# A change to a kernel

A Trainium2 kernel in raw Bass. Each change is traced through the code before it is run; then its result is given, and at the end why.

## The inputs

From the reference program:

~~~python
kernel_name = 'mk_decoder_postln_d2_seqx_r4_038e91'
~~~

The reference program's inputs, by name, type and shape:

~~~text
x: float32 [32, 256, 256]
ctx_1024: float32 [32, 77, 256]
mask_BxS2_ik0: int32 [32, 77]
L0_attn_Wq: float32 [256, 256]
L0_attn_bq: float32 [256]
L0_attn_Wk: float32 [256, 256]
L0_attn_bk: float32 [256]
L0_attn_Wv: float32 [256, 256]
L0_attn_bv: float32 [256]
L0_attn_Wo: float32 [256, 256]
L0_attn_bo: float32 [256]
L0_xattn_w_q: float32 [256, 256]
L0_xattn_w_kv: float32 [256, 512]
L0_xattn_w_proj: float32 [256, 256]
L0_xattn_b_proj: float32 [256]
L0_xattn_g_x: float32 [256]
L0_xattn_b_x: float32 [256]
L0_xattn_g_kv: float32 [256]
L0_xattn_b_kv: float32 [256]
L0_ffn_attn_mask: bool [1024, 1024]
L0_ffn_Wg: float32 [256, 16]
L0_ffn_Wq: float32 [16, 256, 64]
L0_ffn_bq: float32 [16, 64]
L0_ffn_Wkv: float32 [16, 256, 128]
L0_ffn_bkv: float32 [16, 128]
L0_ffn_Wo: float32 [16, 64, 256]
L0_ffn_bo: float32 [256]
L0_ffn_ln_g: float32 [256]
L0_ffn_ln_b: float32 [256]
L1_attn_g: float32 [256]
L1_attn_W_in: float32 [1024, 256]
L1_attn_W_out: float32 [256, 512]
L1_attn_conv_w: float32 [512, 4]
L1_attn_conv_b: float32 [512]
L1_attn_W_x: float32 [33, 512]
L1_attn_W_dt: float32 [512, 1]
L1_attn_b_dt: float32 [512]
L1_attn_A_log: float32 [512, 16]
L1_attn_D: float32 [512]
L1_xattn_Wq: float32 [256, 256]
L1_xattn_bq: float32 [256]
L1_xattn_Wk: float32 [256, 256]
L1_xattn_bk: float32 [256]
L1_xattn_Wv: float32 [256, 256]
L1_xattn_bv: float32 [256]
L1_xattn_Wo: float32 [256, 256]
L1_xattn_bo: float32 [256]
L1_ffn_w_gate: float32 [1024, 256]
L1_ffn_w_up: float32 [1024, 256]
L1_ffn_w_down: float32 [256, 1024]
~~~

## The kernel

This version passes the check below. Parts that the changes do not touch are left out, as marked.

~~~python
import concourse.bass as bass
from concourse import mybir
from contextlib import ExitStack
fp32 = mybir.dt.float32
bf16 = mybir.dt.bfloat16
i32 = mybir.dt.int32
ALU = mybir.AluOpType
ACT = mybir.ActivationFunctionType
AX = mybir.AxisListType
P = 128
B = 32
S = 256
D = 256
T = S // P
C = D // P
H = 16
DH = D // H
CTX = 77
PAIRS = B // 2
LN_EPS = 1e-5
class Stage:
# ... lines 22 to 29 left out
    def sb(self, name, shape, dt=fp32):
        return self.ctx.enter_context(self.nc.sbuf_tensor(f"{self.name}_{name}", shape, dt))
    def ps(self, name, shape, dt=fp32):
        return self.ctx.enter_context(self.nc.psum_tensor(f"{self.name}_{name}", shape, dt))
    def sem(self, name):
        return self.nc.alloc_semaphore(name=f"{self.name}_{name}")
    def block(self):
        return self.ctx.enter_context(self.nc.Block())
class Chain:
    def __init__(self, eng, sem, per_turn):
        self.eng, self.sem, self.per_turn, self.done, self.turn = eng, sem, per_turn, 0, None
    def begin(self, turn):
        assert self.turn is None
        self.base, self.turn, self.n = self.done, turn, 0
    def end(self, turns):
        assert self.n == self.per_turn, (self.n, self.per_turn)
        self.done, self.turn = self.base + turns * self.per_turn, None
    def mark(self, ins):
        ins.then_inc(self.sem, 1)
        if self.turn is None:
            self.done += 1
        else:
            self.n += 1
    def wait(self):
        if self.turn is None:
            self.eng.wait_ge(self.sem, self.done)
        else:
            self.eng.wait_ge(self.sem, self.turn * self.per_turn + (self.base + self.n))
    def __call__(self, ins):
        self.mark(ins)
        self.wait()
def in_turns(eng, step, turns, per, around, link=None):
# ... lines 62 to 77 left out
def batch_tiles(x, b):
    return x[b].rearrange("(t p) d -> p t d", p=P)
# ... lines 80 to 87 left out
        link(v.scalar_tensor_tensor(out=rest[:, :] if k == 1 else out[:, :], in0=parts[:, k, :],
                                    scalar=pick[:, k:k + 1], in1=rest[:, :], op0=ALU.mult, op1=ALU.add))
def linear_attention(nc, x_in, x_out, wqT, bq, wkvT, bkv, woT, bo, ident_d, blocks_d):
# ... lines 91 to 96 left out
    with Stage(nc, "la") as st:
        sb, ps, sem = st.sb, st.ps, st.sem
        ident = sb("ident", [P, P])
# ... lines 100 to 134 left out
        y_stored = [sem(f"y_stored{p}") for p in range(2)]
# ... lines 136 to 141 left out
        proj_made, res_added = sem("proj_made"), sem("res_added")
        var_ready, rstd_ready, y_ready = sem("var_ready"), sem("rstd_ready"), sem("y_ready")
        dve_chain, pool_chain = sem("dve_chain"), sem("pool_chain")
# ... lines 145 to 153 left out
        def _(sp):
# ... lines 155 to 160 left out
            def store(j, b):
                sp.wait_ge(y_ready, number(j, b) + 1)
                sp.dma_start(batch_tiles(x_out, number(j, b)), y[:, b % 2]).then_inc(y_stored[b % 2], 16)
# ... lines 164 to 288 left out
        def _(dve):
# ... lines 290 to 293 left out
            def residual(j, b):
# ... lines 295 to 298 left out
                dve.wait_ge(res_added, number(j, b) + 1)
# ... lines 300 to 306 left out
            def finish(j, b):
                p = b % 2
                dve.wait_ge(rstd_ready, number(j, b) + 1)
                dve.wait_ge(y_stored[p], 32 * j + 16 * (b // 2 + 1))
# ... lines 311 to 313 left out
                last.then_inc(y_ready, 1)
            def batch(this, before, two_back):
# ... lines 316 to 327 left out
                dve.tensor_tensor(kv_in[:, p], pK[:, :, :], bkv_r[:, :].unsqueeze(1).broadcast_to([P, T, 2 * D]),
                                  ALU.add).then_inc(kv_biased, 1)
# ... lines 330 to 332 left out
                dve.scalar_tensor_tensor(out=k[:, p], in0=ek[:, p], scalar=1.0, in1=rk[:, p],
                                         op0=ALU.min, op1=ALU.add).then_inc(qk_ready, 1)
# ... lines 335 to 344 left out
def cross_attention(nc, name, x_in, x_out, ctx_d, wq_d, wkv_d, wo_d, bo_d, ident_d, heads_d,
                    bq_d=None, bk_d=None, bv_d=None, mask_d=None, norms_d=None):
    normed, masked = norms_d is not None, mask_d is not None
# ... lines 348 to 353 stand in the diff
        head_of = sb("head_of", [P, HB])
        wq = sb("wq", [P, C, D])
# ... lines 356 to 368 left out
        fillr = sb("fillr", [P, 1])
# ... lines 370 to 375 left out
        cx = sb("cx", [CTX, 4, D])
        mask_i = sb("mask_i", [P, 4, CTX], i32)
        seen = sb("seen", [P, 4, CTX])
        fill_row = sb("fill_row", [P, 4, CTX], bf16)
# ... lines 380 to 386 left out
        cn = sb("cn", [CTX, 2, D])
        xT = sb("xT", [P, 2, C, S])
        cT = sb("cT", [P, 2, C, CTX])
# ... lines 390 to 403 stand in the diff
        mv = sb("mv", [P, 2, T, 2])
        veps = sb("veps", [P, 2, T])
        neg = sb("neg", [P, 2, T])
        rstd = sb("rstd", [P, 2, T])
# ... lines 408 to 414 stand in the diff
        c_loaded = [sem(f"c_loaded{b}") for b in range(4)]
        y_stored = [sem(f"y_stored{p}") for p in range(2)]
# ... lines 417 to 422 stand in the diff
        rec_head_ready = sem("rec_head_ready")
        p_ready, bias_added = sem("p_ready"), sem("bias_added")
        oT_made, oT_ready, proj_made, res_added = sem("oT_made"), sem("oT_ready"), sem("proj_made"), sem("res_added")
        var_ready, rstd_ready, y_ready = sem("var_ready"), sem("rstd_ready"), sem("y_ready")
        dve_chain, pool_chain = sem("dve_chain"), sem("pool_chain")
        bq4_ready, bv_turned, bv_copied, bv_made, bo_ready = sem("bq4_ready"), sem("bv_turned"), sem("bv_copied"), sem("bv_made"), sem("bo_ready")
        block = st.block()
        ctx_used = n_ready if normed else cT_made
        U = T * C
# ... lines 432 to 440 left out
        def batches(eng, batch, link=None):
# ... lines 442 to 444 left out
        def unit_number(j, b, u):
            return (4 * U) * j + (U * b + u)
        last_batch = (B // 4 - 1, 3)
        @block.sync
        def _(sp):
            for dst, src in loads:
# ... lines 451 to 478 stand in the diff
        def _(pe):
            def turn_x(j, b, before):
# ... lines 481 to 491 left out
            def turn_ctx(j, b):
                if not normed:
                    pe.wait_ge(c_loaded[b], 16 * j + 16)
# ... lines 495 to 517 left out
            def scores(j, b, u):
# ... lines 519 to 523 left out
                for h in range(2):
                    rows = slice(h * P // 2, (h + 1) * P // 2)
                    if masked:
                        pe.matmul(pS[u % 2][:, h, 0:HB * CTX], ones[rows, :],
                                  fill_row[rows, b, :].unsqueeze(1).broadcast_to([P // 2, HB, CTX]), start=True, stop=False)
                    last = pe.matmul(pS[u % 2][:, h, 0:HB * CTX], qT[rows, p, c, t * P:(t + 1) * P], kheads[rows, p, c, :],
                                     start=not masked, stop=True)
                last.then_inc(scores_made, 1)
            def turn(j, b, u):
                m = unit_number(j, b, u)
# ... lines 534 to 555 stand in the diff
                    pe.wait_ge(oT_ready, 2 * number(j, b) + 2)
                    if ahead is not None:
                        pe.wait_ge(q_copied, number(*ahead) + 1)
                for c in range(C):
                    last = pe.matmul(pG[0][:, t * D:(t + 1) * D], oT[:, b % 2, c, t * P:(t + 1) * P], wo[:, c, :],
# ... lines 561 to 606 left out
            pe.wait_ge(v_copied, 1)
# ... lines 608 to 613 left out
        def _(act):
# ... lines 615 to 632 left out
            def copy_k(j, b):
                act.wait_ge(kv_made, number(j, b) + 1)
                for f in range(C):
                    last = act.activation(kT[:, b % 2, f, :], pG[1][:, f * CTX:(f + 1) * CTX], ACT.Identity,
                                          **(dict(bias=bqk[:, 1, f:f + 1]) if bk_d is not None else {}))
# ... lines 638 to 646 stand in the diff
                act.wait_ge(low_ready, m + 3)
                if not (type(m) is int and m < 2):
                    act.wait_ge(p_ready, m - 1)
                act.activation(e[:, u % 2], low[:, u % 2], ACT.Exp).then_inc(e_ready, 1)
# ... lines 651 to 657 stand in the diff
                act.activation(oT[:, b % 2, c, :], pG[1 - c][:, 0:S], ACT.Copy).then_inc(oT_ready, 1)
            def batch(this, nxt, after, before, two_before):
# ... lines 660 to 685 left out
            def norm_apply(j, b):
# ... lines 687 to 690 left out
                act.activation(cn[:, p, :], cx[:, b, :], ACT.Identity, bias=n_shift[0:CTX, p, T:T + 1],
                               scale=n_rstd[0:CTX, p, T:T + 1]).then_inc(n_ready, 1)
            def finish(j, b):
                p = b % 2
                act.wait_ge(rstd_ready, number(j, b) + 1)
                act.wait_ge(y_stored[p], 32 * j + 16 * (b // 2 + 1))
                for t in range(T):
                    last = act.activation(y[:, p, t, :], r[:, p, t, :], ACT.Identity, bias=shift[:, p, t:t + 1], scale=rstd[:, p, t:t + 1])
                last.then_inc(y_ready, 1)
            act.wait_ge(w_loaded, 16 * len(loads))
            act.wait_ge(setup_done, 1)
            act.sem_inc(eT_copied, 2)
            if bq_d is not None:
                act.wait_ge(bv_turned, 1)
                act.activation(bvT[:, :, :].rearrange("p c q -> p (c q)"), pG[0][:, 0:D], ACT.Copy).then_inc(bv_copied, 1)
                act.activation(bq4[:, :], bqk[:, 0, :], ACT.Copy, scale=0.25).then_inc(bq4_ready, 1)
# ... lines 707 to 724 left out
        def _(pool):
            def norm_scale(j, b):
# ... lines 727 to 729 left out
                link(pool.tensor_tensor(n_veps[:, p], n_mv[:, p, :, 1], eps[:, :], ALU.add))
                link(pool.tensor_tensor(n_rstd[:, p], n_veps[:, p], minus_half[:, :], ALU.pow))
                pool.tensor_tensor(n_shift[:, p], n_neg[:, p], n_rstd[:, p], ALU.mult).then_inc(n_rstd_ready, 1)
            def divide(j, b, u):
                m = unit_number(j, b, u)
# ... lines 735 to 741 stand in the diff
                pool.wait_ge(k_copied, number(j, b) + 1)
                if masked:
                    link(pool.tensor_tensor(kT[:, p], kT[:, p], seen[:, b].unsqueeze(1).broadcast_to([P, C, CTX]), ALU.mult))
                for c in range(C):
                    last = pool.tensor_tensor(kheads[:, p, c, :].rearrange("p (h s) -> p h s", h=HB),
                                              kT[:, p, c, :].unsqueeze(1).broadcast_to([P, HB, CTX]),
                                              head_of[:, :].unsqueeze(2).broadcast_to([P, HB, CTX]), ALU.mult)
                last.then_inc(kheads_ready, 1)
            def add_bias(j, b):
                pool.wait_ge(n_ready if normed else xT_made, number(j, b) + 1)
                pool.tensor_tensor(x[:, b], x[:, b], bo[:, :].unsqueeze(1).broadcast_to([P, T, D]), ALU.add).then_inc(bias_added, 1)
# ... lines 753 to 788 left out
        def _(dve):
            def norm_stats(j, b):
                p = b % 2
# ... lines 792 to 802 stand in the diff
                dve.bn_aggr(n_mv[0:CTX, p, T, :], n_stats[0:CTX, p, T, :]).then_inc(n_var, 1)
            def unit(j, b, u):
                dve.wait_ge(scores_made, unit_number(j, b, u) + 1)
                s = pS[u % 2][:, :, 0:HB * CTX].rearrange("p g (h s) -> p g h s", h=HB)
                m = top[:, u % 2, :].rearrange("p (g h) -> p g h", g=2)
                link(dve.tensor_reduce(m, s, AX.X, ALU.max))
                dve.tensor_tensor(low[:, u % 2].rearrange("p (g h s) -> p g h s", g=2, h=HB), s,
                                  m.unsqueeze(3).broadcast_to([P, 2, HB, CTX]), ALU.subtract).then_inc(low_ready, 1)
# ... lines 811 to 832 left out
            def residual(j, b):
# ... lines 834 to 836 left out
                if not (type(j) is int and j == 0 and b < 2):
                    dve.wait_ge(y_ready, number(j, b) - 1)
                link(dve.tensor_tensor(r[:, p], pG[0][:, :].rearrange("p (t d) -> p t d", t=T), x[:, b], ALU.add))
                dve.sem_inc(res_added, 1)
            def moments(j, b):
# ... lines 842 to 844 left out
                link(last)
                dve.memset(spacer[:, :], 0.0)
# ... lines 847 to 858 stand in the diff
                split_in_three(link, fill, fill_rest, fill_parts, pick, fillr)
            dve.sem_inc(setup_done, 1)
            dve.sem_inc(low_ready, 2)
            if bv_d is not None:
                dve.wait_ge(bv_made, 1)
                dve.tensor_tensor(bo[:, :], bo[:, :], pG[0][:, D:2 * D], ALU.add).then_inc(bo_ready, 1)
# ... lines 865 to 873 left out
def expert_attention(nc, x_in, x_out, wg_d, wq_d, wkv_d, wo_d, bqkv_d, bo_d, ln_d, ident_d, iota_d, posmask_d,
# ... lines 875 to 886 left out
    with Stage(nc, "ea") as outer:
        ident = outer.sb("ident", [P, P])
# ... lines 889 to 902 left out
        c_loaded = outer.sem("c_loaded")
        halves = (slice(0, F), slice(F, P))
# ... lines 905 to 919 left out
        with Stage(nc, "route") as st:
            sb, ps, sem = st.sb, st.ps, st.sem
# ... lines 922 to 1075 left out
        with Stage(nc, "expert") as st:
            sb, ps, sem = st.sb, st.ps, st.sem
# ... lines 1078 to 1083 left out
            prob = sb("prob", [4, 2, S])
# ... lines 1085 to 1095 left out
            def of_expert(c, e):
                at = (c * E + e) * 2
# ... lines 1098 to 1104 left out
            def _(pe):
# ... lines 1106 to 1125 left out
                def spread(e):
# ... lines 1127 to 1226 left out
        with Stage(nc, "scatter") as st:
            sb, ps, sem = st.sb, st.ps, st.sem
# ... lines 1229 to 1245 left out
            y_stored = sem("y_stored")
            slots_ready, turn_made, turn_copied, y_made = sem("slots_ready"), sem("turn_made"), sem("turn_copied"), sem("y_made")
            res_added, biased, var_ready = sem("res_added"), sem("biased"), sem("var_ready")
            rstd_ready, shift_ready = sem("rstd_ready"), sem("shift_ready")
            z_ready, scaled, r2_added, y_ready = sem("z_ready"), sem("scaled"), sem("r2_added"), sem("y_ready")
            chain, pool_chain = sem("chain"), sem("pool_chain")
# ... lines 1252 to 1289 left out
            def _(act):
# ... lines 1291 to 1299 left out
                def normalise(out, src, n, which, ready):
                    for t in range(2):
                        at = 2 * which + t
# ... lines 1303 to 1344 left out
            def _(dve):
# ... lines 1346 to 1353 left out
                def first(k):
# ... lines 1355 to 1382 left out
def mamba(nc, x_in, x_out, ct_dram, g_d, win_d, wout_d, conv_d, wx_d, dtp_d, alog_d, ident_d):
    DI = wout_d.shape[0]
    IC = DI // P
    N = alog_d.shape[2]
    GB = 2
    NG = B // GB
    TT = GB * T
    GS = GB * S
# ... lines 1391 to 1394 left out
    with Stage(nc, "ma") as st:
        sb, ps, sem = st.sb, st.ps, st.sem
        ident = sb("ident", [P, P])
# ... lines 1398 to 1420 left out
        xc = sb("xc", [P, 2, IC, GS])
        sz = sb("sz", [P, 2, TT, DI])
        dt = sb("dt", [P, 2, IC, GS])
        b_t = sb("b_t", [P, 2, TT, N])
# ... lines 1425 to 1428 left out
        uT = sb("uT", [P, 2, TT, DI])
        bu = sb("bu", [P, 2, TT, DI])
# ... lines 1431 to 1435 left out
        ln1 = gT
# ... lines 1437 to 1442 left out
        py = ps("py", [P, TT, DI])
        pbu = [ps(f"pbu{k}", [P, GS]) for k in range(2)]
        pm = [ps(f"pm{k}", [P, GS]) for k in range(2)]
        w_loaded, x_loaded, xr_loaded, y_stored = sem("w_loaded"), sem("x_loaded"), sem("xr_loaded"), sem("y_stored")
        ct_stored = sem("ct_stored")
        c_loaded = [sem(f"c_loaded{k}") for k in range(4)]
# ... lines 1449 to 1453 left out
        w_ready, one_ready, ln_ready, rest_ready = sem("w_ready"), sem("one_ready"), sem("ln_ready"), sem("rest_ready")
        dt_ready, b_made, b_copied = sem("dt_ready"), sem("b_made"), sem("b_copied")
        u_ready, uT_made, uT_copied = sem("u_ready"), sem("uT_made"), sem("uT_copied")
        bu_ready, bu_turned = sem("bu_ready"), sem("bu_turned")
        dve_tile_ready, pool_tile_ready = sem("dve_tile_ready"), sem("pool_tile_ready")
        a_ready, scanned, multiplied = sem("a_ready"), sem("scanned"), sem("multiplied")
        summed, gated, yv_made, yv_copied, out_made = sem("summed"), sem("gated"), sem("yv_made"), sem("yv_copied"), sem("out_made")
        var_ready, rstd_ready, y_ready = sem("var_ready"), sem("rstd_ready"), sem("y_ready")
        act_chain, dve_chain, pool_chain = sem("act_chain"), sem("dve_chain"), sem("pool_chain")
        block = st.block()
        loads = [(ident[:, :], ident_d), (gain[:, :], g_d), (win[:, :, :], win_d.rearrange("(c p) f -> p c f", p=P)),
# ... lines 1465 to 1472 stand in the diff
            if link:
                link.turn = None
# ... lines 1475 to 1477 left out
            with eng.Fori(0, turns) as j:
# ... lines 1479 to 1487 left out
        def _(sp):
            def load_x(g):
                sp.dma_start(x[:, :, :], xf_in[g]).then_inc(x_loaded, 16)
            def load_xr(g):
                sp.dma_start(xr[:, :, :], xf_in[g]).then_inc(xr_loaded, 16)
            def load_c(g, par, s):
                if s == 0:
                    sp.wait_ge(ct_stored, 16 * g + 32)
                sp.dma_start(crep[:, s % 4], ct_dram[par, 1 + N + s, :].partition_broadcast(P)).then_inc(c_loaded[s % 4], 16)
# ... lines 1497 to 1499 left out
            def store_y(g, half):
                sp.wait_ge(y_ready, 2 * g + (half + 1))
                sp.dma_start(xf_out[g][:, 2 * half:2 * half + 2, :], y[:, 2 * half:2 * half + 2, :]).then_inc(y_stored, 16)
# ... lines 1503 to 1536 left out
        def _(pe):
# ... lines 1538 to 1591 left out
            def turn_state(g, s, c):
                if c == 0:
                    pe.wait_ge(bu_ready, N * g + (s + 1))
                    if s in DVE_TILES:
                        pe.wait_ge(dve_tile_ready, tiles_until(DVE_TILES, N) * g + tiles_until(DVE_TILES, s))
                    if s in POOL_TILES:
                        pe.wait_ge(pool_tile_ready, tiles_until(POOL_TILES, N) * g + tiles_until(POOL_TILES, s))
# ... lines 1599 to 1610 left out
            def add_skip(par, c):
                for t in range(TT):
                    pe.matmul(py[:, t, c * P:(c + 1) * P], xc[:, par, c, t * P:(t + 1) * P], skip[:, c, :],
                              start=False, stop=False)
# ... lines 1615 to 1626 left out
            def project_out(g, t, piece):
# ... lines 1628 to 1630 left out
                if t == 2 and piece == 0:
                    pe.wait_ge(y_ready, 2 * g + 1)
# ... lines 1633 to 1636 left out
                    last = pe.matmul(out, yv[:, c, t * P:(t + 1) * P], wout[:, c, :], start=False, stop=(c == IC - 1))
                if t % 2 == 1 and piece == 1:
# ... lines 1639 to 1649 stand in the diff
                for s in range(N):
                    for c in range(IC):
                        turn_state(g, s, c)
                        at = IC * s + c
                        if at < LAG and not first:
                            late = K - LAG + at
# ... lines 1656 to 1660 left out
                        if s == 0 and c >= 2 and prep:
                            turn_x(n, c - 2)
                        if 1 <= s < 1 + IC and c == 3 and prep:
                            for k in range(C):
                                project_x(n, s - 1, k)
                        if (s, c) in GATED and not first:
# ... lines 1667 to 1674 stand in the diff
                            spread_l(n)
                        if (s, c) == (9, 2) and prep:
                            turn_b(n)
                        if (s, c) in Z and prep:
                            project_z(n, *Z[s, c], first)
                        if (s, c) in U and prep:
                            turn_u(n, U[s, c])
# ... lines 1682 to 1699 left out
            pe.wait_ge(y_ready, 2 * NG - 2)
# ... lines 1701 to 1706 left out
        def _(act):
            link = Chain(act, act_chain, 0)
            def copy_z(n, par, t):
# ... lines 1710 to 1712 left out
                act.activation(sz[:, par, t, :], pm[1][:, :], ACT.Copy).then_inc(z_copied, 1)
# ... lines 1714 to 1717 left out
            def copy_xT(n, c):
                act.wait_ge(xT_made, 2 * n + (c + 1))
                act.activation(xnT[:, c, :], pm[c][:, :], ACT.Copy, scale=gain[:, c:c + 1]).then_inc(xT_copied, 1)
            def first_tap(n, par, f):
                act.wait_ge(in_made, IC * n + (f + 1))
                act.activation(xc[:, par, f, :], pm[0][:, :], ACT.Identity, bias=conv[:, f, 4:5], scale=conv[:, f, 3:4]).then_inc(tap_ready, 1)
            def silu_x(n, par):
                act.wait_ge(conv_done, IC * n + IC)
                act.activation(xc[:, par], xc[:, par], ACT.Silu).then_inc(silu_done, 1)
# ... lines 1727 to 1729 left out
            def copy_parameters(n):
                act.wait_ge(ct_made, n + 1)
                act.wait_ge(ct_stored, 16 * n + 16)
                act.activation(ct[0:2 * N + 1, :], pm[0][0:2 * N + 1, :], ACT.Copy).then_inc(ct_copied, 1)
            def copy_b(n, par):
                act.wait_ge(b_made, n + 1)
                act.activation(b_t[:, par], pm[0][:, :].rearrange("p (t k) -> p t k", t=TT)[:, :, 1:N + 1], ACT.Copy).then_inc(b_copied, 1)
# ... lines 1737 to 1748 left out
            def step_log(n, half):
                act.wait_ge(one_ready, 2 * n + (half + 1))
                act.activation(ln1[:, 2 * half:2 * half + 2, :], one_av[:, 2 * half:2 * half + 2, :], ACT.Ln).then_inc(ln_ready, 1)
            def copy_uT(n, par, c):
                act.wait_ge(uT_made, IC * n + (c + 1))
                act.activation(uT[:, par, :, c * P:(c + 1) * P], pm[0][:, :].rearrange("p (t d) -> p t d", t=TT),
                               ACT.Copy).then_inc(uT_copied, 1)
            def copy_gated(g, t):
                act.wait_ge(yv_made, TT * g + (t + 1))
                act.activation(yv[:, :, t * P:(t + 1) * P], pm[1][:, :].rearrange("p (c t) -> p c t", c=IC),
                               ACT.Copy).then_inc(yv_copied, 1)
            def scale_b(g, par, s):
# ... lines 1761 to 1764 left out
                for t in range(TT - DVE_TILES.get(s, 0) - POOL_TILES.get(s, 0)):
                    last = act.activation(bu[:, s % 2, t, :], uT[:, par, t, :], ACT.Copy, scale=b_t[:, par, t, s:s + 1])
                last.then_inc(bu_ready, 1)
            def decay(g, par, s):
                for c in range(IC):
                    if s == 0:
                        act.wait_ge(dt_ready, IC * g + (c + 1))
                    act.wait_ge(scanned, K * g + (IC * s + c + 1))
# ... lines 1773 to 1779 stand in the diff
                for s in range(N):
                    if s != 6:
                        decay(g, par, s)
                    if 2 <= s < 2 + IC and prep:
                        first_tap(n, np_, s - 2)
                    if s == 1 and prep:
# ... lines 1786 to 1854 left out
            groups(act, group, turns=NG // 2 - 2)
            for t in range(TT):
# ... lines 1857 to 1863 stand in the diff
                link.mark(pool.tensor_tensor(rms[:, :], ms[:, :], minus_half[:, :], ALU.pow))
            def rms_diagonal(n):
                link.wait()
                if not (type(n) is int and n == 0):
                    pool.wait_ge(xT_made, 2 * n)
                pool.tensor_tensor(rdiag[:, :, :], ident[:, :].unsqueeze(1).broadcast_to([P, TT, P]),
                                   rms[:, :].unsqueeze(2).broadcast_to([P, TT, P]), ALU.mult).then_inc(rdiag_ready, 1)
            def times_c(g, s, c):
                pool.wait_ge(scanned, K * g + (IC * s + c + 9))
                if c == 0:
                    pool.wait_ge(c_loaded[s % 4], (4 * 16) * g + 16 * (s // 4 + 1))
                pool.wait_ge(summed, K * g + (IC * s + c + 1))
                pool.tensor_tensor(ch[:, s % 2, c], h[:, s % 2, c], crep[:, s % 4, :], ALU.mult).then_inc(multiplied, 1)
            def scale_tile(g, par, s):
                pool.wait_ge(uT_copied, IC * g + IC)
                pool.wait_ge(b_copied, g + 1)
# ... lines 1880 to 1899 stand in the diff
                for s in range(N):
                    for c in range(IC):
                        times_c(g, s, c)
# ... lines 1903 to 1914 stand in the diff
            pool.memset(ones[:, :], 1.0)
            link(pool.memset(minus_half[:, :], -0.5))
            pool.wait_ge(w_loaded, 16 * len(loads))
            pool.sem_inc(multiplied, 2 * IC)
            pool.sem_inc(summed, 2 * IC)
# ... lines 1920 to 1927 stand in the diff
            for half in range(2):
                rstd_of(NG - 1, half)
        @block.vector
        def _(dve):
            link = Chain(dve, dve_chain, 2 * (2 + 2 * IC + 2))
# ... lines 1933 to 1945 left out
            def one_plus(n, half):
                k = slice(2 * half, 2 * half + 2)
                dve.wait_ge(w_ready, 2 * n + (half + 1))
                dve.tensor_scalar(one_av[:, k, :], av[:, k, :], 1.0, None, ALU.add).then_inc(one_ready, 1)
# ... lines 1950 to 1954 left out
                link.mark(last)
            def take_lost(n, c):
# ... lines 1957 to 1962 stand in the diff
                dve.wait_ge(bu_turned, K * g + (IC * s + c + 9))
                dve.tensor_tensor_scan(out=h[:, s % 2, c, :], data0=a[:, s % 2, c, :], data1=pbu[c % 2][:, :],
                                       initial=0.0, op0=ALU.mult, op1=ALU.add).then_inc(scanned, 1)
# ... lines 1966 to 1990 left out
            def finish(g, t):
                if t % 2 == 0:
                    dve.wait_ge(rstd_ready, 2 * g + (t // 2 + 1))
                    dve.wait_ge(y_stored, 32 * g + 16 * (t // 2 + 1))
                last = dve.tensor_scalar(y[:, t, :], pm[1][:, (t % 2) * D:(t % 2 + 1) * D], mv[:, t, 0:1], rstd[:, t:t + 1],
# ... lines 1996 to 2003 stand in the diff
                    for c in range(IC):
                        if not first and (s, c) in ((1, 2), (1, 3)):
                            for t in (2 * c - 4, 2 * c - 3):
                                gate(g - 1, 1 - par, t)
                        if 2 <= s < 2 + IC and c in (1, 2) and prep:
                            for k in ((1,), (2, 3))[c - 1]:
# ... lines 2010 to 2016 stand in the diff
                        if prep and (s, c) in ((9, 3), (10, 1)):
# ... lines 2018 to 2025 stand in the diff
            for p in range(2):
# ... lines 2027 to 2029 left out
            dve.tensor_scalar(twice[:, :], ident[:, :], 2.0, None, ALU.mult)
# ... lines 2031 to 2036 left out
            dve.sem_inc(setup_done, 1)
            dve.sem_inc(bu_turned, 2 * IC)
            dve.sem_inc(scanned, 8)
            dve.sem_inc(gated, TT)
# ... lines 2041 to 2045 left out
            for half in range(2):
# ... lines 2047 to 2052 stand in the diff
            for half in range(2):
                for t in (2 * half, 2 * half + 1):
# ... lines 2055 to 2058 left out
def bit_ffn(nc, x_in, x_out, wgu_d, wd_d, ident_d):
    I = wd_d.shape[0]
    IC = I // P
# ... lines 2062 to 2066 left out
    with Stage(nc, "ff") as st:
        sb, ps, sem = st.sb, st.ps, st.sem
        ident = sb("ident", [P, P])
# ... lines 2070 to 2109 left out
        y_stored = [sem(f"y_stored{p}") for p in range(2)]
# ... lines 2111 to 2114 left out
        down_made, res_added, var_ready, y_ready = sem("down_made"), sem("res_added"), sem("var_ready"), sem("y_ready")
        chain, pool_chain = sem("chain"), sem("pool_chain")
# ... lines 2117 to 2119 left out
        def tiles(eng, slot, link=None):
# ... lines 2121 to 2134 left out
        def _(sp):
# ... lines 2136 to 2143 left out
            def store(j, b):
                sp.wait_ge(y_ready, BT * j + (2 * (b + 1) + 4))
                sp.dma_start(batch_tiles(x_out, XB * j + b), y[:, b % 2]).then_inc(y_stored[b % 2], 16)
# ... lines 2147 to 2437 left out
~~~

## The check

Each version is built for the chip and then run in the instruction-level simulator with its race detector on. The run must end, and the outputs must be finite and agree with the reference within bounds. A version can fail by a data race, a semaphore race, a deadlock, NaN or inf, wrong values, a read of memory that it has not written, or a refusal by the build. The simulator fills memory that was never written with NaN and refuses most reads of bytes that still belong to an earlier tile.

## Change 1, to the kernel above

~~~diff
--- before.py
+++ after.py
@@ -348,6 +348,10 @@
     HC = H // C
     HB = HC // 2
     W = 2 * DH
+    BL = -(-HC * CTX // P)
+    spread = 16 * (HC + BL - 1)
+    cuts = sorted({h * CTX for h in range(HC)} | {k * P for k in range(1, BL)})
+    pieces = list(zip(cuts, cuts[1:] + [HC * CTX]))
     with Stage(nc, name) as st:
         sb, ps, sem = st.sb, st.ps, st.sem
         ident = sb("ident", [P, P])
@@ -390,14 +394,15 @@
         qT = sb("qT", [P, 2, C, S])
         kT = sb("kT", [P, 2, C, CTX])
         kheads = sb("kheads", [P, 2, C, HB * CTX])
-        v = sb("v", [CTX, 2, H, W])
+        v = sb("v", [CTX, 2, D])
+        v_blocks = sb("v_blocks", [P, 2, C, HB, 2, W])
         top = sb("top", [P, 2, HC])
         low = sb("low", [P, 2, HC * CTX])
         e = sb("e", [P, 2, HC * CTX])
         esum = sb("esum", [P, 2, HC])
         rec_head = sb("rec_head", [P, 4, HC])
-        prob = sb("prob", [P, 2, HC * CTX])
-        eT = sb("eT", [CTX, C, HC, T, P])
+        prob = sb("prob", [P, 2, BL * P])
+        eT = sb("eT", [P, C, BL, T, P])
         oT = sb("oT", [P, 2, C, S])
         r = sb("r", [P, 2, T, D])
         stats = sb("stats", [P, 2, T, 6])
@@ -408,7 +413,8 @@
         shift = sb("shift", [P, 2, T])
         y = sb("y", [P, 2, T, D])
         pS = [ps(f"pS{k}", [P, 2, 512]) for k in range(2)]
-        pE = [ps(f"pE{h}", [CTX, HB, P]) for h in range(2)]
+        pE = [ps(f"pE{h}", [P, 4, P]) for h in range(2)]
+        halves = [range(0, BL - BL // 2), range(BL - BL // 2, BL)]
         pG = [ps(f"pG{g}", [P, 512]) for g in range(2)]
         w_loaded, setup_done = sem("w_loaded"), sem("setup_done")
         x_loaded = [sem(f"x_loaded{b}") for b in range(4)]
@@ -417,6 +423,8 @@
         n_var, n_rstd_ready, n_ready = sem("n_var"), sem("n_rstd_ready"), sem("n_ready")
         xT_made, xT_copied, cT_made, cT_copied = sem("xT_made"), sem("xT_copied"), sem("cT_made"), sem("cT_copied")
         q_made, q_copied, kv_made, k_copied = sem("q_made"), sem("q_copied"), sem("kv_made"), sem("k_copied")
+        v_spread = [sem(f"v_spread{p}") for p in range(2)]
+        mask_loaded = [sem(f"mask_loaded{q}") for q in range(2)]
         v_copied, kheads_ready = sem("v_copied"), sem("kheads_ready")
         scores_made, low_ready = sem("scores_made"), sem("low_ready")
         e_ready, eT_made, eT_copied = sem("e_ready"), sem("eT_made"), sem("eT_copied")
@@ -451,28 +459,42 @@
                 sp.dma_start(dst, src).then_inc(w_loaded, 16)
             def load_x(b, at):
                 sp.dma_start(x[:, b], batch_tiles(x_in, at)).then_inc(x_loaded[b], 16)
-            def load_ctx(b, at):
-                sp.dma_start(cx[:, b], ctx_d[at]).then_inc(c_loaded[b], 16)
-                if masked:
-                    sp.dma_start(mask_i[:, b], mask_d[at].partition_broadcast(P)).then_inc(c_loaded[b], 16)
-            for b in range(4):
-                load_x(b, b)
-                load_ctx(b, b)
+            def load_ctx(n):
+                sp.dma_start(cx[:, n % 4], ctx_d[n]).then_inc(c_loaded[n % 4], 16)
+                if masked and n % 2 == 0:
+                    for k in range(2):
+                        sp.dma_start(mask_i[:, (n + k) % 4], mask_d[n + k].partition_broadcast(P)).then_inc(mask_loaded[n % 4 // 2], 16)
+            def store(n):
+                sp.wait_ge(y_ready, n + 1)
+                sp.dma_start(batch_tiles(x_out, n), y[:, n % 2]).then_inc(y_stored[n % 2], 16)
+            def spread_v(n):
+                p = n % 2
+                sp.wait_ge(v_copied, n + 1)
+                for lo, hi in pieces:
+                    h, k = lo // CTX, lo // P
+                    sp.dma_start(v_blocks[lo - k * P:hi - k * P, p, :, h // 2, k - h // 2, (h % 2) * DH:(h % 2 + 1) * DH],
+                                 v[lo - h * CTX:hi - h * CTX, p, :].rearrange("s (c h e) -> s c h e", c=C, h=HC)[:, :, h, :]
+                                 ).then_inc(v_spread[p], 16)
+            for n in range(4):
+                load_x(n, n)
+                load_ctx(n)
             for p in range(2):
                 sp.sem_inc(y_stored[p], 16)
-            def store(j, b):
-                p = b % 2
-                sp.wait_ge(y_ready, 4 * j + (b + 1))
-                sp.dma_start(batch_tiles(x_out, 4 * j + b), y[:, p]).then_inc(y_stored[p], 16)
-            with sp.Fori(0, B // 4 - 1) as j:
-                for b in range(4):
-                    sp.wait_ge(ctx_used, 4 * j + (b + 1))
-                    load_ctx(b, 4 * j + (b + 4))
-                    sp.wait_ge(res_added, 4 * j + (b + 1))
-                    load_x(b, 4 * j + (b + 4))
-                    store(j, b)
-            for b in range(4):
-                store(B // 4 - 1, b)
+            spread_v(0)
+            for n in range(B):
+                for ahead in ((4, 5) if n == 0 else (n + 5,)):
+                    if ahead < B:
+                        sp.wait_ge(ctx_used, ahead - 3)
+                        load_ctx(ahead)
+                if n >= 2:
+                    store(n - 2)
+                if n + 1 < B:
+                    spread_v(n + 1)
+                if n >= 1 and n + 3 < B:
+                    sp.wait_ge(res_added, n)
+                    load_x((n + 3) % 4, n + 3)
+            store(B - 2)
+            store(B - 1)
             for p in range(2):
                 sp.wait_ge(y_stored[p], 16 * (B // 2 + 1))
         @block.tensor
@@ -534,22 +556,22 @@
                 pe.wait_ge(p_ready, m + 1)
                 for h in range(2):
                     pe.wait_ge(eT_copied, 2 * m + (h + 1))
-                    for i in range(HB):
-                        at = (h * HB + i) * CTX
-                        last = pe.transpose(pE[h][:, i, :], prob[:, u % 2, at:at + CTX], ident[:, :])
+                    for i, k in enumerate(halves[h]):
+                        last = pe.transpose(pE[h][:, i, :], prob[:, u % 2, k * P:(k + 1) * P], ident[:, :])
                     last.then_inc(eT_made, 1)
             def values(j, b, c, nxt):
                 if c == 0:
                     pe.wait_ge(k_copied, number(*(nxt if nxt is not None else (j, b))) + 1)
                     pe.wait_ge(v_copied, number(*(nxt if nxt is not None else (j, b))) + 1)
+                    pe.wait_ge(v_spread[b % 2], spread * (2 * j) + spread * (b // 2 + 1))
                 elif not (type(j) is int and j == 0 and b == 0):
                     pe.wait_ge(res_added, number(j, b))
                 pe.wait_ge(eT_copied, 2 * unit_number(j, b, T * c + T) + 2)
                 out = pG[1 - c][:, 0:S]
-                for h in range(HC):
-                    at = (h // 2) * W
-                    last = pe.matmul(out[at:at + W, :], v[:, b % 2, c * HC + h, :], eT[:, c, h, :, :].rearrange("s t p -> s (t p)"),
-                                     start=(h % 2 == 0), stop=(h % 2 == 1))
+                for i in range(HB):
+                    for k in range(2):
+                        last = pe.matmul(out[i * W:(i + 1) * W, :], v_blocks[:, b % 2, c, i, k, :],
+                                         eT[:, c, i + k, :, :].rearrange("s t p -> s (t p)"), start=(k == 0), stop=(k == 1))
                 last.then_inc(oT_made, 1)
             def project_out(j, b, t, ahead):
                 if t == 0:
@@ -638,9 +660,9 @@
                 last.then_inc(k_copied, 1)
             def copy_v(j, b):
                 act.wait_ge(kv_made, number(j, b) + 1)
-                for half in range(2):
-                    last = act.activation(v[:, b % 2, :, :].rearrange("s (i k) w -> s i k w", k=2)[:, :, half, half * DH:(half + 1) * DH],
-                                          pG[1][0:CTX, D:2 * D].rearrange("s (i k e) -> s i k e", k=2, e=DH)[:, :, half, :], ACT.Copy)
+                if not (type(j) is int and j == 0 and b < 2):
+                    act.wait_ge(v_spread[b % 2], spread * (2 * j) + spread * (b // 2))
+                last = act.activation(v[:, b % 2, :], pG[1][0:CTX, D:2 * D], ACT.Copy)
                 last.then_inc(v_copied, 1)
             def expo(j, b, u):
                 m = unit_number(j, b, u)
@@ -651,7 +673,7 @@
             def turned(j, b, u):
                 for h in range(2):
                     act.wait_ge(eT_made, 2 * unit_number(j, b, u) + (h + 1))
-                    act.activation(eT[:, u // T, h * HB:(h + 1) * HB, u % T, :], pE[h][:, :, :],
+                    act.activation(eT[:, u // T, halves[h][0]:halves[h][-1] + 1, u % T, :], pE[h][:, 0:len(halves[h]), :],
                                    ACT.Copy).then_inc(eT_copied, 1)
             def copy_o(j, b, c):
                 act.wait_ge(oT_made, 2 * number(j, b) + (c + 1))
@@ -735,7 +757,7 @@
                 pool.wait_ge(rec_head_ready, m + 1)
                 if not (type(m) is int and m < 2):
                     pool.wait_ge(eT_made, 2 * m - 2)
-                pool.tensor_tensor(prob[:, u % 2].rearrange("p (h s) -> p h s", h=HC), e[:, u % 2].rearrange("p (h s) -> p h s", h=HC),
+                pool.tensor_tensor(prob[:, u % 2, 0:HC * CTX].rearrange("p (h s) -> p h s", h=HC), e[:, u % 2].rearrange("p (h s) -> p h s", h=HC),
                                    rec_head[:, u, :].unsqueeze(2).broadcast_to([P, HC, CTX]), ALU.mult).then_inc(p_ready, 1)
             def spread_k(j, b):
                 p = b % 2
@@ -792,11 +814,12 @@
                 dve.wait_ge(x_loaded[b], 16 * j + 16)
                 for t in range(T):
                     dve.bn_stats(n_stats[:, p, t, :], x[:, b, t, :])
-                dve.wait_ge(c_loaded[b], L * j + L)
+                dve.wait_ge(c_loaded[b], 16 * j + 16)
                 link(dve.bn_stats(n_stats[0:CTX, p, T, :], cx[:, b, :]))
-                if masked:
-                    dve.tensor_scalar(seen[:, b, :], mask_i[:, b, :], 0.0, None, ALU.not_equal)
-                    dve.tensor_scalar(fill_row[:, b, :], mask_i[:, b, :], 0.0, fillr[:, 0:1], ALU.is_equal, ALU.mult)
+                if masked and b % 2 == 0:
+                    dve.wait_ge(mask_loaded[b // 2], 32 * j + 32)
+                    dve.tensor_scalar(seen[:, b:b + 2, :], mask_i[:, b:b + 2, :], 0.0, None, ALU.not_equal)
+                    dve.tensor_scalar(fill_row[:, b:b + 2, :], mask_i[:, b:b + 2, :], 0.0, fillr[:, 0:1], ALU.is_equal, ALU.mult)
                 dve.memset(spacer[:, :], 0.0)
                 for t in range(T):
                     dve.bn_aggr(n_mv[:, p, t, :], n_stats[:, p, t, :])
@@ -847,12 +870,12 @@
                 for t in range(T):
                     last = dve.bn_aggr(mv[:, p, t, :], stats[:, p, t, :])
                 last.then_inc(var_ready, 1)
-            L = 16 * (1 + masked)
             link = Chain(dve, dve_chain, 4 * (2 * U + 2 + normed))
             dve.wait_ge(w_loaded, 16 * len(loads))
             dve.memset(ones[:, :], 1.0)
             dve.memset(n_mv[:, :, :, :], 1.0)
-            link(dve.memset(v[:, :, :, :], 0.0))
+            dve.memset(prob[:, :, HC * CTX:], 0.0)
+            link(dve.memset(v_blocks[:, :, :, :, :, :], 0.0))
             if masked:
                 dve.tensor_tensor(pick[:, :], ident[:, 0:3], ident[:, P // 2:P // 2 + 3], ALU.add)
                 link(dve.memset(fill[:, :], -1e9))
@@ -1465,8 +1488,8 @@
                  (wout[:, :, :], wout_d.rearrange("(c p) f -> p c f", p=P)),
                  (wx_cols[:, :, :], wx_d.rearrange("(c p) f -> p c f", p=P)),
                  (conv[:, :, :], conv_d), (dtp[:, :, :], dtp_d), (A[:, :, :], alog_d)]
-        DVE_TILES = {1: 1, 6: 1, 7: 2, 8: 2, 9: 2, 10: 2, 11: 1, 15: 1}
-        POOL_TILES = {2: 1, 3: 1, 4: 1, 5: 1}
+        DVE_TILES = {1: 1, 7: 2, 8: 1, 9: 1, 10: 1, 11: 1, 13: 1, 14: 1, 15: 1}
+        POOL_TILES = {2: 1, 3: 1, 4: 1, 5: 1, 6: 1, 8: 1, 9: 1, 10: 1}
         def tiles_until(table, s):
             return sum(n for k, n in table.items() if k <= s)
         def groups(eng, group, link=None, turns=NG // 2 - 1):
@@ -1639,11 +1662,11 @@
                     last.then_inc(out_made, 1)
             GATED = {(2, 2): 0, (2, 3): 1, (3, 1): 2, (3, 2): 3}
             OUT = {(4, 1): (0, 0), (4, 2): (0, 1), (5, 0): (1, 0), (5, 1): (1, 1),
-                   (8, 0): (2, 0), (8, 1): (2, 1), (8, 2): (3, 0), (8, 3): (3, 1)}
+                   (8, 3): (2, 0), (9, 0): (2, 1), (9, 1): (3, 0), (9, 3): (3, 1)}
             PARAMETERS = {(6, 2): 0, (6, 3): 1, (7, 0): 2, (7, 1): 3}
-            Z = {(12, 0): (0, 0), (12, 1): (0, 1), (12, 3): (1, 0), (13, 0): (1, 1),
+            Z = {(12, 1): (0, 0), (12, 2): (0, 1), (12, 3): (1, 0), (13, 0): (1, 1),
                  (13, 2): (2, 0), (13, 3): (2, 1), (14, 1): (3, 0), (14, 2): (3, 1)}
-            U = {(13, 1): 0, (14, 0): 1, (14, 3): 2, (15, 0): 3}
+            U = {(13, 3): 0, (14, 0): 1, (14, 3): 2, (15, 0): 3}
             def group(g, par, first, last):
                 n, prep = g + 1, not last
                 done = 0
@@ -1667,8 +1690,8 @@
                             turn_gated(g - 1, GATED[s, c], prep)
                         if (s, c) in OUT and not first:
                             project_out(g - 1, *OUT[s, c])
-                        if s in (6, 10) and c < 2:
-                            add_skip(par, c + (2 if s == 10 else 0))
+                        if s in (10, 12) and c in (0, 2):
+                            add_skip(par, c // 2 + (2 if s == 12 else 0))
                         if (s, c) in PARAMETERS and prep:
                             parameters(n, 1 - par, PARAMETERS[s, c])
                         if (s, c) == (7, 2) and prep:
@@ -1773,7 +1796,7 @@
                     act.activation(a[:, s % 2, c, :].rearrange("p (b t) -> p b t", b=GB)[:, :, 1:S],
                                    dt[:, par, c, :].rearrange("p (b t) -> p b t", b=GB)[:, :, 1:S],
                                    ACT.Exp, scale=A[:, c, s:s + 1]).then_inc(a_ready, 1)
-            SQUARES = {11: (0,), 12: (1, 2), 13: (3,)}
+            SQUARES = {2: (0, 1), 3: (2,), 4: (3,)}
             def group(g, par, first, last):
                 n, prep, np_ = g + 1, not last, 1 - par
                 ahead = not (type(g) is int and g + 2 >= NG)
@@ -1857,7 +1880,7 @@
                 copy_gated(NG - 1, t)
         @block.gpsimd
         def _(pool):
-            link = Chain(pool, pool_chain, 2 * (2 + IC + 2))
+            link = Chain(pool, pool_chain, 2 * (2 + 2))
             def rms_of(n):
                 pool.wait_ge(ssq_ready, TT * n + TT)
                 link(pool.tensor_tensor(ms[:, :], ssq[:, :], eps6[:, :], ALU.add))
@@ -1880,20 +1903,15 @@
                 pool.wait_ge(bu_turned, K * g + (IC * s + 4))
                 pool.tensor_tensor(bu[:, s % 2, TT - 1, :], uT[:, par, TT - 1, :],
                                    b_t[:, par, TT - 1, s:s + 1].broadcast_to([P, DI]), ALU.mult).then_inc(pool_tile_ready, 1)
-            def step_input(n, par, c, k):
-                if k == 0:
-                    pool.wait_ge(rest_ready, IC * n + (c + 1))
-                    link(pool.tensor_tensor(dt[:, par, c, :], dt[:, par, c, :], ln1[:, c, :], ALU.add))
-                    pool.sem_inc(dt_ready, 1)
-                else:
-                    pool.tensor_tensor(u[:, c, :], dt[:, par, c, :], xc[:, par, c, :], ALU.mult).then_inc(u_ready, 1)
+            def step_input(n, par, c):
+                pool.wait_ge(rest_ready, IC * n + (c + 1))
+                pool.tensor_tensor(dt[:, par, c, :], dt[:, par, c, :], ln1[:, c, :], ALU.add).then_inc(dt_ready, 1)
             def rstd_of(g, half):
                 k = slice(2 * half, 2 * half + 2)
                 pool.wait_ge(var_ready, 2 * g + (half + 1))
                 link(pool.tensor_tensor(veps[:, k], mv[:, k, 1], eps5[:, k], ALU.add))
                 pool.tensor_tensor(rstd[:, k], veps[:, k], minus_half[:, k], ALU.pow).then_inc(rstd_ready, 1)
-            INPUTS = {(11, 0): (0, 0), (11, 1): (0, 1), (11, 2): (1, 0), (11, 3): (1, 1),
-                      (12, 1): (2, 0), (12, 2): (2, 1), (12, 3): (3, 0), (13, 0): (3, 1)}
+            INPUTS = {(11, 1): 0, (11, 3): 1, (12, 1): 2, (12, 3): 3}
             def group(g, par, first, last):
                 n, prep = g + 1, not last
                 ahead = not (type(g) is int and g + 2 >= NG)
@@ -1903,12 +1921,12 @@
                         if c == 0 and s + 1 in POOL_TILES:
                             scale_tile(g, par, s + 1)
                         if prep and (s, c) in INPUTS:
-                            step_input(n, 1 - par, *INPUTS[s, c])
-                        if (s, c) in ((6, 1), (9, 3)) and not first:
+                            step_input(n, 1 - par, INPUTS[s, c])
+                        if (s, c) in ((6, 1), (10, 3)) and not first:
                             rstd_of(g - 1, 0 if s == 6 else 1)
-                        if s == 14 and c == 1 and ahead:
+                        if s == 6 and c == 2 and ahead:
                             rms_of(g + 2)
-                        if s == 15 and c == 1 and ahead:
+                        if s == 7 and c == 1 and ahead:
                             rms_diagonal(g + 2)
             pool.memset(eps6[:, :], 1e-6 * D)
             pool.memset(eps5[:, :], LN_EPS)
@@ -1920,8 +1938,7 @@
             rms_of(0)
             rms_diagonal(0)
             for c in range(IC):
-                for k in range(2):
-                    step_input(0, 0, c, k)
+                step_input(0, 0, c)
             rms_of(1)
             rms_diagonal(1)
             groups(pool, group, link, turns=NG // 2 - 2)
@@ -1957,6 +1974,9 @@
                 if c % 2 == 0:
                     link.wait()
                 dve.tensor_tensor(ln1[:, c, :], ln1[:, c, :], one_av[:, c, :], ALU.subtract).then_inc(rest_ready, 1)
+            def step_input(n, par, c):
+                dve.wait_ge(dt_ready, IC * n + (c + 1))
+                dve.tensor_tensor(u[:, c, :], dt[:, par, c, :], xc[:, par, c, :], ALU.mult).then_inc(u_ready, 1)
             def scan(g, s, c):
                 dve.wait_ge(multiplied, K * g + (IC * s + c + 1))
                 dve.wait_ge(a_ready, K * g + (IC * s + c + 1))
@@ -1996,8 +2016,9 @@
                                          ALU.subtract, ALU.mult)
                 if t % 2 == 1:
                     last.then_inc(y_ready, 1)
-            STATS = {(5, 2): 0, (5, 3): 1, (9, 0): 2, (9, 1): 3}
-            FINISH = {(7, 0): 0, (7, 1): 1, (10, 2): 2, (10, 3): 3}
+            STATS = {(5, 2): 0, (5, 3): 1, (10, 0): 2, (10, 1): 3}
+            INPUTS = {(13, 0): 0, (13, 1): 1, (13, 3): 2, (14, 0): 3}
+            FINISH = {(7, 0): 0, (7, 1): 1, (11, 2): 2, (11, 3): 3}
             def group(g, par, first, last):
                 n, prep, ahead = g + 1, not last, not (type(g) is int and g + 2 >= NG)
                 for s in range(N):
@@ -2010,7 +2031,7 @@
                                 convolve(n, 1 - par, s - 2, k)
                         if not first and (s, c) in STATS:
                             y_stats(g - 1, STATS[s, c])
-                        if not first and (s, c) in ((6, 0), (9, 2)):
+                        if not first and (s, c) in ((6, 0), (10, 2)):
                             y_var(g - 1, 0 if s == 6 else 1)
                         if not first and (s, c) in FINISH:
                             finish(g - 1, FINISH[s, c])
@@ -2018,8 +2039,10 @@
                             one_plus(n, s - 9)
                         if prep and (s, c) in ((11, 0), (12, 0)):
                             lost_part(n, s - 11)
-                        if prep and (s, c) in ((11, 1), (11, 3), (12, 2), (13, 0)):
-                            take_lost(n, {(11, 1): 0, (11, 3): 1, (12, 2): 2, (13, 0): 3}[s, c])
+                        if prep and (s, c) in ((11, 1), (11, 3), (12, 1), (12, 3)):
+                            take_lost(n, {(11, 1): 0, (11, 3): 1, (12, 1): 2, (12, 3): 3}[s, c])
+                        if prep and (s, c) in INPUTS:
+                            step_input(n, 1 - par, INPUTS[s, c])
                         scan(g, s, c)
                         if c < DVE_TILES.get(s + 1, 0):
                             scale_tile(g, par, s + 1, c)
@@ -2047,6 +2070,8 @@
                 lost_part(0, half)
                 for c in (2 * half, 2 * half + 1):
                     take_lost(0, c)
+            for c in range(IC):
+                step_input(0, 0, c)
             groups(dve, group, link, turns=NG // 2 - 2)
             for t in range(TT):
                 gate(NG - 1, (NG - 1) % 2, t)
~~~

### Trace

1. Hunks in order.
 - Cross attention constants: `BL`, `spread`, `cuts`, `pieces`.
 - Buffers: `v` shrinks to [77,2,256]; `v_blocks` is new; `prob` is padded; `eT` becomes [P,C,BL,T,P].
 - PSUM: `pE` becomes [P,4,P], with `halves`.
 - Semaphores: `v_spread`, `mask_loaded`.
 - SP: the loop is unrolled, with `spread_v` and paired mask loads.
 - PE: transposes by 128-column blocks; `values` over two K=128 blocks.
 - ACT: one copy of V with a wait; `turned` by `halves`.
 - Pool: `prob` is written to 616 columns.
 - DVE: masks by pairs; memsets of the pad and of `v_blocks`.
 - Mamba: tile tables; OUT/Z/U slots; `add_skip`; `SQUARES`; pool chain size; `u` moves from Pool to DVE; rms, rstd, stats, finish and take_lost slots.

2. Pieces. HC=8, HB=4, 8*77=616, BL=5. Cuts are 0,77,128,154,231,256,308,384,385,462,512,539, so 12 pieces. `spread`=16*(8+5-1)=192=12*16. The index `k - h // 2` gives, in order, 0,0,1,0,0,1,0,1,1,0,1,1, never outside 0..1. Piece 384:385 has h=4, k=3, one row: `v_blocks` row 0 from `v` row 76. Both sides have shape [rows,2,16], and partitions come from dim 0. Correct.

3. Values. Head pair i spans 154i..154i+154, within blocks i and i+1; i=3 spans 462..616 in blocks 3 and 4. Each output is 32 partitions starting at 32i, so each pair owns a quadrant. `start=(k == 0)` clears only that quadrant's bits, as the Trainium skill's PSUM page describes the zero region. Even heads land in columns 0..15 and odd ones in 16..31, as before.

4. Unwritten bytes. Could a K=128 contraction meet NaN? Block 4 takes prob columns 512..640, and 616..640 come from `dve.memset(prob[:, :, HC * CTX:], 0.0)`. Rows of `v_blocks` belonging to other heads are zero from the linked memset before `setup_done`. ACT waits `setup_done`, then increments `v_copied`, and SP's spread waits for that. Every `eT` row is written because transposes fill 128 partitions. Closed.

5. PSUM and sizes. `pE[h]` is 4*128*4=2048 bytes, one bank each. `halves` are 0..2 and 3..4, at most three used. `pS` takes four banks, `pE` two, `pG` two: eight. In SBUF, `eT` falls from 16384 to 10240 bytes, `v` plus `v_blocks` goes from 4096 to 6144, and `prob` gains 192. The net shrinks.

6. `v_spread` counts. For n=4j+b, PE waits 192*(2j+b//2+1), the number of same-parity spreads through n. n=0: 192; n=6 (j=1,b=2): 768; n=31: 3072. ACT's `copy_v(n)` waits 192*(n//2), meaning spread n-2 has read `v`. Could spread n+2 increments meet PE's wait for n? Spread n+2 needs `v_copied` n+3, which needs kv_made(n+2). `values(n)` for c=0 waits for the copy of n+1 out of `pG[1]`, and the old `v[b % 2]` needed kv(n+2) to follow values(n). PE matmuls complete in program order, so overwriting `v_blocks[p]` follows its reads too. PE's hidden schedule sets that placement, and no hunk edits it.

7. SP order. Iteration n: ctx n+5 after `ctx_used` n+2; store(n-2) after `y_ready` n-1; spread_v(n+1) after `v_copied` n+2; x n+3 after `res_added` n. n=0: spread 0 already done, ctx 4 and 5, spread 1. n=10: ctx 15, store 8, spread 11, x 13. n=31: store 29, no spread; then stores 30 and 31. Is there a cycle? values(n+1) needs spread(n+1), which needs y of n-2. ACT's `two_before` indicates y of n-2 no later than batch n, one batch ahead of that use. X slot (n-1)%4 is free after residual n-1. Final y_stored is 16*17. No cycle shows.

8. Masks. load_ctx(even n) posts two DMAs on `mask_loaded[n%4//2]`, 32 per j, matched by `32 * j + 32`. Masks 4 and 5 are loaded after n_ready 1. DVE reads both slots before the `bn_aggr` that raises `n_var`, so the overwrite is ordered. New hazard: `seen`/`fill_row` slot b+1 is rewritten one batch earlier, at norm_stats(n), while batch n-3 used it. With stats two batches ahead, that user is this-1, whose `scores_made` DVE already waited for in `unit`. Stats three ahead would be unsafe. The call line is left out, but ACT's `after` argument and two-deep `n_mv` suggest two.

9. Mamba chains. Pool links per group: rms_of gives 2 and rstd_of twice gives 2, so 4, matching `2 * (2 + 2)`. `step_input` no longer links. On DVE the new `step_input` adds no link and take_lost keeps its number, so 2*(2+2*IC+2) stands.

10. `u` on DVE. Pool adds dt at (11,1),(11,3),(12,1),(12,3), after take_lost at the same slots. DVE multiplies at (13,0),(13,1),(13,3),(14,0) after `dt_ready`. Pool at (12,3) needs scan (12,3), already issued when DVE stands at (14,0). PE turns u at (13,3),(14,0),(14,3),(15,0), each at or after its DVE slot. `u`'s previous reader in group g-1 precedes later `bu_turned` values DVE has waited for. The prologue adds `step_input(0, 0, c)` on DVE after take_lost, so `u_ready` gets its first four counts. The edge holds.

11. Squares and rms. ACT squares g+2 at s=2..4; Pool uses them at (6,2), with the diagonal at (7,1). The diagonal waits xT_made 2*(g+2), satisfied by turn_x(g+1) in (0,2),(0,3). Could `ssq` for group 2 overwrite what rms_of(1) still reads? x(2) can replace the single `x` only after turn_x(1), which needs rdiag(1), which follows rms_of(1). Ordered if the load waits for x's reader. SP's place for load_x(g+2) and the squares' scratch output are left out.

12. Output slots. `project_out` for t=2 at (8,3) waits `y_ready` 2g+1, from DVE (7,1). t=3 ends at (9,3), stats at (10,0), var at (10,2), rstd at (10,3), finish at (11,2),(11,3), Z at (12,1). Each producer stands at or before its consumer. `add_skip` at s=10 and 12, c 0 and 2, gives 0,1,2,3 once each.

13. Tile tables. s=8,9,10 are in both tables now; previously they were disjoint. ACT covers TT-1-1=2 tiles, t=0,1. Pool writes TT-1=3. DVE's single tile must be 2. Its `scale_tile` body is left out. If it used TT-1-c, tile 3 would be written twice. ACT's range and PE's two separate `if` waits treat the tables as additive, though that alone does not settle DVE's index. Pool's wait IC*s+4, with an initial 8, equals all turns of s-2, so its slot is free.

14. Weighing. No printed line fails. The riskiest new access is the spread DMA into `v_blocks`, closed by the `v_spread` wait in `values` and the `v_copied` wait on SP. The remaining doubts are the DVE tile index for s=8..10, the squares' x load and scratch, and the mask lookahead; each lies in omitted lines. The first would be a race. The forecast is a pass.

Verdict before the run: it passes the check (chance of passing: 70 in 100).

### Result

The version failed with a data race.

~~~text
RaceCondition: Single-core race (core 0)
WRITE(ma_bu) without proper synchronization with prior op WRITE(ma_bu) which is DVE instruction #2219, but this WRITE is only synchronized with DVE instructions through #2218.
Prior Instruction I-17790 : DVE TensorScalarPtr wait:S[ma_bu_turned]>=36 out=[dt.float32@ma_bu_set+1536:[[4096, 128], [1, 512]]] in=[dt.float32@ma_uT_set+1536:[[4096, 128], [1, 512]], dt.float32@ma_b_t_set+56:[[128, 128], [1, 1]]] op0=AluOpType.mult reverse0=False op1=AluOpType.bypass reverse1=False apply_transpose=False is_tensor_scalar_addr=False is_scalar_tensor_tensor=False is_tensor_tensor_scan=False negate_second_output=False  update:S[ma_dve_tile_ready]++1
Current Instruction I-15770 :  PL TensorTensor wait:S[ma_bu_turned]>=36 out=[dt.float32@ma_bu_set+1536:[[4096, 128], [1, 512]]] in=[dt.float32@ma_uT_set+1536:[[4096, 128], [1, 512]], dt.float32@ma_b_t_set+56:[[128, 128], [0, 512]]] op=AluOpType.mult  update:S[ma_pool_tile_ready]++1
~~~

## Trying a fix

Step 13 found this: `ma_bu_set+1536` is tile 3 of slot 0, and `b_t` offset 56 is s = 8, which both tables now list. DVE #2219 and Pool I-15770 both wait only for `bu_turned` 36. Pool must take tile 2 there.

~~~diff
--- before.py
+++ after.py
@@ -1902,6 +1902,7 @@
                 pool.wait_ge(b_copied, g + 1)
                 pool.wait_ge(bu_turned, K * g + (IC * s + 4))
-                pool.tensor_tensor(bu[:, s % 2, TT - 1, :], uT[:, par, TT - 1, :],
-                                   b_t[:, par, TT - 1, s:s + 1].broadcast_to([P, DI]), ALU.mult).then_inc(pool_tile_ready, 1)
+                t = TT - 1 - DVE_TILES.get(s, 0)
+                pool.tensor_tensor(bu[:, s % 2, t, :], uT[:, par, t, :],
+                                   b_t[:, par, t, s:s + 1].broadcast_to([P, DI]), ALU.mult).then_inc(pool_tile_ready, 1)
             def step_input(n, par, c):
                 pool.wait_ge(rest_ready, IC * n + (c + 1))
~~~

At s = 8, 9 and 10 ACT writes tiles 0 and 1, Pool tile 2 and DVE tile 3, as the message shows for s = 8. At s = 2 to 6 Pool keeps tile 3. The slot wait covers every tile, and PE already waits for both tile semaphores, so no count or size changes. The remaining risk is a second fault later in the Mamba groups, such as the moved squares or the reuse of `x`. Chance of passing: 76 in 100.

The patched version passed the check.

The passing run confirms that Pool's moved index removes the double write and fills tile 2; it was not run on a chip. The patch cures the fault and gives up no overlap and no part of the change. "both wait only for `bu_turned` 36" is false of Pool, whose `scale_tile` also waits for `uT_copied` and `b_copied`. DVE's tile at s = 9 and 10 rests on a left-out body.

## Why change 1 failed

A slot wait orders an engine's write after the earlier turns of that slot, not after another engine's write for the same s. With no wait between the two engines here, only disjoint tile sets keep such writes apart. Before the change no s stood in both tables, which made Pool's fixed `TT - 1` safe.

A chip would be harmed by the code's own arithmetic: for s = 8 no engine writes tile 2, so PE turns what s = 6 left there into the scan's input on any schedule. The run stopped at the race, so no wrong value was seen, and that PE turns tile 2 rests on the left-out part of `turn_state`.

The trace in hindsight. Step 13 reached the place and named the race, but its "DVE's single tile must be 2" was what the sum needs, not what the code does. Step 14 then set the doubt aside because the `scale_tile` body on DVE is left out.

The printed lines settle it nearly as well. In the passing kernel `DVE_TILES` has `1: 1` and `POOL_TILES` has no 1, so ACT writes `range(3)`, tiles 0 to 2. DVE's only call at s=1, with c=0, must therefore write tile 3. No hunk edits that function, and the call `scale_tile(g, par, s + 1, c)` still passes c=0 for s=8. Only a body that already subtracted `POOL_TILES`, pointless with disjoint tables, would escape.

Step 14's "No printed line fails" is false for the same reason: Pool's fixed index is the line that the patched version changes. The recounts of pieces, `spread`, buffer bytes and `v_spread` values hold.

To carry over. When tables that share tiles among engines begin to overlap, write out for each key the set of tiles that each engine writes, taking an unprinted engine's index from a key where it works alone. Together the sets must cover every tile, and they must be disjoint unless a wait orders the engines that share a tile and the last write is the one wanted.
